# A change to a kernel

A Trainium2 kernel in raw Bass. Each change is traced through the code before it is run; then its result is given, and at the end why.

## The inputs

From the reference program:

~~~python
kernel_name = 'mk_xattn_ffn_d1_seqx_r4_b34ea5'
~~~

The reference program's inputs, by name, type and shape:

~~~text
x: float32 [8, 256, 256]
ctx_1024: float32 [8, 77, 256]
L0_xattn_ln_gamma: float32 [256]
L0_xattn_ln_beta: float32 [256]
L0_xattn_w_q: float32 [256, 1024]
L0_xattn_w_kv: float32 [256, 2048]
L0_xattn_w_out: float32 [1024, 256]
L0_xattn_b_out: float32 [256]
L0_xattn_gate: float32 [1]
L0_ffn_w_gate: int32 [768, 256]
L0_ffn_w_up: int32 [768, 256]
L0_ffn_w_down: int32 [256, 768]
~~~

## The kernel

This version passes the check below. Parts that the changes do not touch are left out, as marked.

~~~python
from contextlib import ExitStack
import concourse.bass as bass
from concourse import mybir
F32 = mybir.dt.float32
F32R = mybir.dt.float32r
I32 = mybir.dt.int32
ACT = mybir.ActivationFunctionType
ALU = mybir.AluOpType
AXIS_X = mybir.AxisListType.X
P = 128
BANK = 512
HEADS = 16
EPS = 1e-5
RSQRT_SEED = 0x5F3759DF
HOISTED = 2
PE_ORDER = "T0 S2 T1 X1T S3 V0 XT G0 G1 T2 G2 S0 T3 G3 G4 V1 G5 S1 O0 O1 D0 D1".split()
DVE_ORDER = "LN1 M2 LN Z2 X1 M3 O0 H0 Z3 H1 H2 M0 H3 H4 O1 H5 M1 Z0 Z1 R0 R1 AG Y0 Y1".split()
ACT_ORDER = "Ta C0 C1 X1 E2 O0 X t0 E3 Tb t1 h0 t2 C2 h1 C3 t3 h2 E0 t4 O1 h3 t5 h4 h5 E1".split()
POOL_ORDER = "P2 Ta X P3 h0 B h1 h2 h3 Tb h4 h5 P0 P1".split()
SP_ORDER = "LN RES V OUT".split()
PE_START = "v0 v2 v1 XT v3 v4 v5 FL S0 v6 S1 v7 v8 v9".split()
ACT_START = "Ta X v3 v2 v1 v5 v4 Tb v6 E0 E1 WO".split()
DVE_START = "F0 LN v0 F2 B0 F1 B2 B1 BC BR M0 M1 Z0 v7 v8 v9 Z1".split()
POOL_START = "XS Ta X Tb P0 P1 WO".split()
ACT_TS = "1 3 4 6 7".split()
WARM_UP = (8, 12, 18, 6)
STATS_PER_JOB = 2
EXACT = 4096.0
QUANT = 1.0 / 127.0
def xattn_ffn_kernel(nc, x, ctx_in, ln_gamma, ln_beta, w_q, w_kv, w_out, b_out, gate,
                     w_gate, w_up, w_down, out):
    B, S, D = x.shape
    K = ctx_in.shape[1]
    INNER = w_q.shape[1]
    DH = INNER // HEADS
    HID = w_gate.shape[0]
    DC = D // P
    NT = S // P
    IC = INNER // P
    FC = HID // P
    HK = HEADS * K
    HG = HEADS // 2
    HB = HG // 2
    CR = B * K
    RC = (CR + P - 1) // P
    HALF = B // 2
    HC = HALF * K
    SCALE = DH ** -0.5
    NU = 2 * NT
    GK = HG * K
    BK = HB * K
    Q = NT * P
    WP = 4
    VS = 4
    LN_STEPS = 2 + 9
    X_STEPS = 4 + 12
# ... lines 57 to 60 left out
    v_scratch = nc.dram_tensor("v_scratch", (CR, INNER), F32, kind="Internal").ap()
    whole, weights_in, parts_in, before_loop = ExitStack(), ExitStack(), ExitStack(), ExitStack()
    with whole:
        def sem(name):
            return whole.enter_context(nc.semaphore(name))
        def sb(name, shape, dt=F32, where=whole):
            return where.enter_context(nc.sbuf_tensor(name, shape, dt))
# ... lines 68 to 74 left out
        tgate = sb("tgate", [P, 1])
# ... lines 76 to 115 left out
        xn = sb("xn", [P, DC, Q])
        xn_hi = sb("xn_hi", [P, DC, Q], F32R)
        xn_lo = sb("xn_lo", [P, DC, Q], F32R)
        probs = sb("probs", [P, NU, GK])
        top = sb("top", [P, NU, HG])
# ... lines 121 to 134 left out
        x2_hi = sb("x2_hi", [P, DC, Q], F32R)
        x2_lo = sb("x2_lo", [P, DC, Q], F32R)
# ... lines 137 to 146 left out
        tmp = sb("tmp", [P, NT])
        spare = sb("spare", [P, 1])
        ps = whole.enter_context(nc.psum_tensor("ps", [P, 8, BANK], F32))
        ps_s = ps[:, 0:4, :].rearrange("p (u r) n -> p u r n", u=2)
        ps_p = ps[:, 4:6, :]
        ps_m = ps[:, 6:8, :]
        s_in = {n: sem(f"in_{n}") for n in "ctx wq wv wo wg wu wd small".split()}
        s_wk = [sem(f"in_wk_{i}") for i in range(WP)]
        s_xs = [sem(f"x_for_stats_{i}") for i in range(2)]
# ... lines 156 to 170 left out
        scores_done, pt_done, pv_done = sem("scores_done"), sem("pt_done"), sem("pv_done")
        xt_done, x2t_done, gu_done = sem("xt_done"), sem("x2t_done"), sem("gu_done")
        down_done, proj_done = sem("down_done"), sem("proj_done")
        max_done, sub_done, sum_done, rec_done = sem("max_done"), sem("sub_done"), sem("sum_done"), sem("rec_done")
        olo_done, x2lo_done, gated, hid_done = sem("olo_done"), sem("x2lo_done"), sem("gated"), sem("hid_done")
# ... lines 176 to 178 left out
        xhat_done, y_done = sem("xhat_done"), sem("y_done")
        exp_done, pt_copied, ohi_done = sem("exp_done"), sem("pt_copied"), sem("ohi_done")
        thi_done, tanh_done, hhi_done = sem("thi_done"), sem("tanh_done"), sem("hhi_done")
        x2hi_done, xn_done, xnhi_done = sem("x2hi_done"), sem("xn_done"), sem("xnhi_done")
        probs_done, tlo_done, hlo_done = sem("probs_done"), sem("tlo_done"), sem("hlo_done")
        xres_biased, xnlo_done = sem("xres_biased"), sem("xnlo_done")
        shared = [n for n in PE_ORDER if n in ("X1T", "XT", "G0", "G1", "G2", "G3", "G4", "G5", "D0", "D1", "O0", "O1")]
        bank = {n: i % 2 for i, n in enumerate(shared)}
        def last_user(b, name):
            at = shared.index(name) - 2
            while at >= 0:
                n, k = shared[at], int(shared[at][1]) if shared[at][1].isdigit() else 0
                if n == "XT" and not (isinstance(b, int) and b >= B - 1):
                    return xn_done, DC * (b + 2)
                if n[0] == "O" and not (isinstance(b, int) and b == B):
                    return x1_done, NT * b + k + 1
                if isinstance(b, int) and b == 0 and n in stand_in:
                    return s_dve, by_dve[stand_in[n]]
                if not (isinstance(b, int) and b == 0):
                    if n == "X1T":
                        return x2lo_done, b
                    if n[0] == "G":
                        return hid_done, FC * (b - 1) + k + 1
                    if n[0] == "D":
                        return y_done, NT * (b - 1) + k + 1
                at -= 2
            return None
        def wait(eng, s, value):
            if isinstance(value, int) and value <= 0:
                return
            eng.wait_ge(s, value)
# ... lines 210 to 218 left out
        stand_in = {n: first_f + i for i, n in enumerate(m for m in PE_ORDER if m == "X1T" or m[0] in "GD")}
        copied_at = {"X1" if n == "X1T" else ("H" if n[0] == "G" else "Y") + n[1]: m for n, m in stand_in.items()}
        jobs += [(w, f) for w in ("wg", "wu", "wd") for f in range(FC // 2)]
        other = 6 + 1 - bank["XT"]
        def banks_of(n):
            j = jobs[n]
            if j[0] == "ctx":
                return [j[1]]
            if j[0] == "k":
                at = 2 * ((j[1] + 1) % 3)
                return [at, at + 1]
            if j[0] == "wq":
                return [6 + j[1] % 2]
            if j[0] == "t":
                at = 2 * ((n - first_t) % 4)
                return [at, at + 1]
            if j[0] == "v":
                return [(4, 5, other)[(n - first_v) % 3]]
            return [6 + bank[{m: n for n, m in stand_in.items()}[n]]]
        def job_of(token):
            if token[0] == "v":
                return first_v + int(token[1:])
        act_t = {first_t + i for i in range(4 * IC) if str(i % 8) in ACT_TS}
        both = [n for n in range(first_t)]
# ... lines 243 to 248 left out
        holder, before = {}, []
# ... lines 250 to 252 left out
        def evacuated(eng, n):
            if n in by_act:
                eng.wait_ge(s_act, by_act[n])
            if n in by_dve:
                eng.wait_ge(s_dve, by_dve[n])
        turn_parity = [0]
        def residual_of(b, ago=0):
            return stream[:, (turn_parity[0] + ago) % 2]
        def last(b):
            return isinstance(b, int) and b == B
        def gate_up_psum(b, f):
            return ps[:, f, :] if last(b) else ps_m[:, bank[f"G{f}"], :]
        def rows(r):
            return min(P, CR - r * P)
        def psum_of(n):
            j, b = jobs[n], banks_of(n)[0]
            if j[0] == "ctx":
                return ps[:, b, 0:DC * P].rearrange("p (c r) -> p c r", c=DC)[:, :, 0:rows(j[1])]
            if j[0] == "v":
                return ps[0:rows(j[1]), b, :]
            if j[0] == "k":
                return ps[:, b:b + 2, 0:HC]
            if j[0] == "t":
                return ps[:, b:b + 2, 0:HC].rearrange("p e (b k) -> p e b k", k=K)
            return ps[:, b, :].rearrange("p (c r) -> p c r", c=2)
        def target(n):
            j = jobs[n]
            if j[0] == "v":
                return v_out[0:rows(j[1]), j[1] % VS, j[2] * BANK:(j[2] + 1) * BANK]
            if j[0] == "wg":
                return wg_t[:, :, j[1] * 2 * P:(j[1] + 1) * 2 * P]
            if j[0] == "wu":
                return wu_t[:, :, j[1] * 2 * P:(j[1] + 1) * 2 * P]
            if j[0] == "wd":
                return wd_t[:, 2 * j[1]:2 * j[1] + 2, :]
            return t_all[:, j[3], j[2] * HALF:(j[2] + 1) * HALF,
                         2 * j[1] * K:2 * (j[1] + 1) * K].rearrange("p b (e k) -> p e b k", e=2)
        def parts(n):
            j = jobs[n]
            if j[0] == "ctx":
                cols = slice(j[1] * P, j[1] * P + rows(j[1]))
                return [(psum_of(n), ct_hi[:, :, cols], ct_lo[:, :, cols])]
            if j[0] == "k":
                return [(psum_of(n), kt_hi[:, j[1], :].rearrange("p (n c) -> p n c", n=2),
                         kt_lo[:, j[1], :].rearrange("p (n c) -> p n c", n=2))]
            pairs = slice(2 * j[1], 2 * j[1] + 2)
            return [(psum_of(n), wqt_hi[:, pairs, :], wqt_lo[:, pairs, :])]
        def rsqrt(step, r, v, half, tmp):
            tt = nc.gpsimd.tensor_tensor
            n = v.shape[1]
            step(tt(half, v, consts[:, 1, 0:n], ALU.mult))
            step(nc.gpsimd.tensor_scalar(r.bitcast(I32), v.bitcast(I32), -0.5, RSQRT_SEED, ALU.mult, ALU.add))
            for _ in range(3):
                step(tt(tmp, r, r, ALU.mult))
                step(tt(tmp, tmp, half, ALU.mult))
                step(tt(tmp, tmp, consts[:, 2, 0:n], ALU.add))
                step(tt(r, tmp, r, ALU.mult))
        def start(order, stages):
            for name in order:
                part, fn, *args = stages.get(name, (None, None))
                if part == "start":
                    fn(*args)
                elif part == "next":
                    fn(0, *args)
                else:
                    stages["job"](job_of(name))
        def batches(eng, order, stages):
            def body(b, now=True, ffn=True, nxt=True, parity=1):
                turn_parity[0] = b % 2 if isinstance(b, int) else parity
                for name in order:
                    part, fn, *args = stages[name]
                    if part == "now" and now:
                        fn(b, *args)
                    if part == "ffn" and ffn:
                        fn(b, *args)
                    if part == "ffn" and not ffn and "fill" in stages:
                        stages["fill"](name)
                    if part == "next" and nxt:
                        fn(b + 1, *args)
            body(0, ffn=False)
            for b in range(1, B - 1):
                body(b)
            body(B - 1, nxt=False)
            body(B, now=False, nxt=False)
        block = whole.enter_context(nc.Block())
        @block.sync
        def _(sp):
            def weights_in_place(i):
                for f in range(FC // 2):
                    evacuated(sp, first_f + i * FC // 2 + f)
                sp.dma_start((wg, wu, wd)[i][:].bitcast(F32), (wg_t, wu_t, wd_t)[i][:]).then_inc(s_wf[i], 16)
            def load_res(b):
                if isinstance(b, int) and b == 0:
                    sp.wait_ge(s_job, last_v + 1)
                if isinstance(b, int) and b == 1:
                    sp.wait_ge(s_wf[0], 16)
                if not (isinstance(b, int) and b < 2):
                    sp.wait_ge(y_out, 16 * (b - 1))
                sp.dma_start(residual_of(b), x_dram[:, b]).then_inc(xres_in, 16)
            def load_ln(n):
                wait(sp, xhat_done, NT * n)
                sp.dma_start(x_ln[:], x_dram[:, n]).then_inc(xln_in, 16)
            def store(b):
                sp.wait_ge(y_done, NT * b)
                sp.dma_start(out_dram[:, b - 1], residual_of(b, 1)).then_inc(y_out, 16)
            def load_v(n):
                if isinstance(n, int) and n == 1:
                    weights_in_place(0)
                    weights_in_place(1)
                    sp.wait_ge(s_vrest, 16 * (RC - 1))
                wait(sp, pv_done, NU * n)
                sp.dma_start(v[:], v_scratch.rearrange("(b k) n -> b k n", k=K)[n]).then_inc(v_in, 16)
                if isinstance(n, int) and n == 1:
                    weights_in_place(2)
            sp.dma_start(ctx_raw[:, 0:RC - 1, :],
                         ctx_rows[0:(RC - 1) * P, :].rearrange("(r p) d -> p r d", p=P)).then_inc(s_in["ctx"], 16)
            sp.dma_start(ctx_raw[0:rows(RC - 1), RC - 1, :], ctx_rows[(RC - 1) * P:CR, :]).then_inc(s_in["ctx"], 16)
            w_kv_rows = w_kv.rearrange("(c p) n -> p c n", p=P)
            for i in range(WP):
                cols = slice(i * INNER // WP, (i + 1) * INNER // WP)
                sp.dma_start(wk_raw[:, :, cols], w_kv_rows[:, :, cols]).then_inc(s_wk[i], 16)
                if i == 0:
                    sp.dma_start(wq_raw[:], w_q.rearrange("(c p) n -> p c n", p=P)).then_inc(s_in["wq"], 16)
            sp.dma_start(wv_raw[:], w_kv_rows[:, :, INNER:2 * INNER]).then_inc(s_in["wv"], 16)
            for name, raw, w in (("wg", wg_raw, w_gate), ("wu", wu_raw, w_up), ("wd", wd_raw, w_down)):
                sp.dma_start(raw[:].bitcast(I32), w.rearrange("(r p) n -> p r n", p=P)).then_inc(s_in[name], 16)
            for b in range(B - 1, -1, -1):
                if b < B - 2:
                    sp.wait_ge(s_stat, NT * (B - 2 - b))
                sp.dma_start((x_hat if b % 2 else x_ln)[:], x_dram[:, b]).then_inc(xln_in if b == 0 else s_xs[b % 2], 16)
            sp.wait_ge(s_job, last_t + 1)
            sp.dma_start(wo_raw[:], w_out.rearrange("(i p) n -> p i n", p=P)).then_inc(s_in["wo"], 16)
            for r in range(RC):
                for n in range(2):
                    evacuated(sp, first_v + 2 * r + n)
                sp.dma_start(v_scratch[r * P:r * P + rows(r), :],
                             v_out[0:rows(r), r % VS, :]).then_inc(s_vfirst if r == 0 else s_vrest, 16)
                if r == 1:
                    sp.wait_ge(s_vfirst, 16)
                    load_v(0)
            batches(sp, SP_ORDER, {"RES": ("now", load_res), "LN": ("next", load_ln),
                                   "OUT": ("ffn", store), "V": ("next", load_v)})
            sp.wait_ge(y_out, 16 * B)
        @block.tensor
        def _(pe):
# ... lines 398 to 471 left out
            def warm_up(at, times):
                for _ in range(times):
                    mm(ps[:, at, 0:P], ident[:], ident[:], start=True, stop=True)
            def transpose_largest():
                pe.wait_ge(s_row, 1)
                evacuated(pe, last_t - 2)
                nc.tensor.transpose(ps[0:1, 3, 0:P], largest_row[:], ident[:]).then_inc(s_rows, 1)
# ... lines 479 to 485 left out
            def claim(b, name):
                if isinstance(b, int) and b < 0:
                    return
                user = last_user(b, name)
                if user:
                    pe.wait_ge(*user)
            def scores(b, u):
# ... lines 493 to 495 left out
                    pe.wait_ge(xnlo_done, b + 1)
                if t == 0:
                    pe.wait_ge(tlo_done, 2 * b + g + 1)
                wait(pe, sub_done, NU * b + u - 1)
                if isinstance(b, int) and b == 0 and u == 1:
                    pe.wait_ge(s_flag, 1)
                qs = slice(t * P, (t + 1) * P)
                for r in range(2):
                    o = ps_s[:, u % 2, r, 0:BK]
                    cols = slice((g * HG + r * HB) * K, (g * HG + (r + 1) * HB) * K)
                    for c in range(DC):
                        mm(o, xn_hi[:, c, qs], t_hi[:, c, cols], start=c == 0, stop=False)
                        mm(o, xn_hi[:, c, qs], t_lo[:, c, cols], start=False, stop=False)
                        ins = mm(o, xn_lo[:, c, qs], t_hi[:, c, cols], start=False, stop=c == DC - 1)
                ins.then_inc(scores_done, 1)
            def transpose_probs(b, g, t):
                u = NT * g + t
                pe.wait_ge(probs_done, NU * b + u + 1)
                if isinstance(b, int) and b == 0 and u == 0:
                    for n in range(last_v - 2, last_v + 1):
                        evacuated(pe, n)
                for q in range(2):
                    m = 2 * t + q
                    if m < 2:
                        wait(pe, olo_done, NU * b + 2 * g + m - 1)
                    else:
                        pe.wait_ge(pt_copied, 8 * b + 4 * g + m - 1)
                    for h in range(HB):
                        hh = q * HB + h
                        ins = nc.tensor.transpose(ps_p[0:K, m % 2, h * P:(h + 1) * P],
                                                  probs[:, u, hh * K:(hh + 1) * K], ident[:])
                    ins.then_inc(pt_done, 1)
            def values(b, g):
                pe.wait_ge(pt_copied, 8 * b + 4 * g + 4)
                if g == 0:
                    pe.wait_ge(v_in, 16 * (b + 1))
                for i in range(2):
                    for pair in range(2):
                        for e in range(2):
                            h = 4 * i + 2 * pair + e
                            gh = g * HG + h
                            ins = mm(ps_p[e * DH:(e + 1) * DH, i, pair * Q:(pair + 1) * Q],
                                     v[:, gh * DH:(gh + 1) * DH], pt[:, h, :], start=True, stop=True)
                    ins.then_inc(pv_done, 1)
            def transpose_x(n):
                pe.wait_ge(xhat_done, NT * (n + 1))
                if isinstance(n, int) and n == 0:
                    evacuated(pe, last_t)
                claim(n - 1, "XT")
                for c in range(DC):
                    for t in range(NT):
                        ins = nc.tensor.transpose(ps_m[:, bank["XT"], c * Q + t * P:c * Q + (t + 1) * P],
                                                  x_hat[:, t, c * P:(c + 1) * P], ident[:])
                ins.then_inc(xt_done, 1)
            def transpose_x1(b):
                if last(b):
                    warm_up(0, WARM_UP[2])
                pe.wait_ge(x1hat_done, NT * b)
                for c in range(DC):
                    for t in range(NT):
                        ins = nc.tensor.transpose(ps_m[:, bank["X1T"], c * Q + t * P:c * Q + (t + 1) * P],
                                                  x1_hat[:, t, c * P:(c + 1) * P], ident[:])
                ins.then_inc(x2t_done, 1)
                if last(b):
                    warm_up(0, WARM_UP[3])
            def whole(ap, general):
                return ap.bitcast(F32) if general else ap
            def gate_up(b, f, general):
                if f == 0:
                    pe.wait_ge(s_wf[0], 16)
                    pe.wait_ge(s_wf[1], 16)
                    pe.wait_ge(x2hi_done, b)
                    pe.wait_ge(x2lo_done, b)
                if not last(b):
# ... lines 570 to 577 left out
            def last_down(general):
                for f in range(FC):
                    pe.wait_ge(hlo_done, FC * (B - 1) + f + 1)
                    for t in range(NT):
                        o = ps_m[:, bank[f"D{t}"], 0:D]
                        ts = slice(t * P, (t + 1) * P)
                        mm(o, whole(h_hi[:, f, ts], general), whole(wd[:, f, :], general), start=f == 0, stop=False)
                        ins = mm(o, whole(h_lo[:, f, ts], general), whole(wd[:, f, :], general), start=False, stop=f == FC - 1)
                        if f == FC - 1:
                            ins.then_inc(down_done, 1)
            def down(b, t, general):
# ... lines 589 to 594 left out
                    pe.wait_ge(hhi_done, FC * b)
                    pe.wait_ge(hlo_done, FC * b)
                claim(b, f"D{t}")
                o = ps_m[:, bank[f"D{t}"], 0:D]
                ts = slice(t * P, (t + 1) * P)
                for f in range(FC):
                    mm(o, whole(h_hi[:, f, ts], general), whole(wd[:, f, :], general), start=f == 0, stop=False)
                    ins = mm(o, whole(h_lo[:, f, ts], general), whole(wd[:, f, :], general), start=False, stop=f == FC - 1)
                ins.then_inc(down_done, 1)
            def project(b, t):
                if isinstance(b, int) and b == 0 and t == 0:
                    pe.wait_ge(s_wol, 1)
                if t == 0:
                    pe.wait_ge(ohi_done, NU * (b + 1))
                    pe.wait_ge(olo_done, NU * (b + 1))
                claim(b, f"O{t}")
                o = ps_m[:, bank[f"O{t}"], 0:D]
                ts = slice(t * P, (t + 1) * P)
                for i in range(IC):
                    mm(o, o_hi[:, i, ts], wo_hi[:, i, :], start=i == 0, stop=False)
# ... lines 615 to 639 left out
        def _(act):
# ... lines 641 to 646 left out
            def copy(n):
                act.wait_ge(s_job, n + 1)
                if n < first_t:
                    for part in parts(n):
                        ins = nc.scalar.copy(part[1], part[0])
                    ins.then_inc(s_act, 1)
                else:
                    if jobs[n][0] == "v" and jobs[n][1] == VS:
                        act.wait_ge(s_vfirst, 16)
                    nc.scalar.copy(target(n), psum_of(n)).then_inc(s_act, 1)
            def wk_part(i):
                cols = slice(i * INNER // WP, (i + 1) * INNER // WP)
                act.wait_ge(s_wk[i], 16)
                nc.scalar.copy(wk_hi[:, :, cols], wk_raw[:, :, cols]).then_inc(s_wkh, 1)
            def wout_hi():
                act.wait_ge(s_in["wo"], 16)
                act.wait_ge(s_job, last_v + 1)
                nc.scalar.copy(wo_hi[:], wo_raw[:]).then_inc(s_woh, 1)
            for n in act_jobs:
                if n < first_v:
# ... lines 667 to 672 left out
                if n == first_t - 1:
                    act.wait_ge(s_in["small"], 64)
                    nc.scalar.activation(tgate[:], tgate[:], ACT.Tanh).then_inc(s_tgate, 1)
            def exponentials(b, u):
                act.wait_ge(sub_done, NU * b + u + 1)
                nc.scalar.activation(probs[:, u, :], probs[:, u, :], ACT.Exp, scale=SCALE).then_inc(exp_done, 1)
            def copy_pt(b, g, t):
                for q in range(2):
                    m = 4 * g + 2 * t + q
                    act.wait_ge(pt_done, 8 * b + m + 1)
                    if t == 0 and q == 0:
                        wait(act, pv_done, NU * b + 2 * g)
                        if isinstance(b, int) and b == 0 and g == 0:
                            act.wait_ge(s_vrest, 16 * (RC - 1))
                    nc.scalar.copy(pt[:, q * HB:(q + 1) * HB, t * P:(t + 1) * P],
                                   ps_p[0:K, m % 2, :].rearrange("k (h q) -> k h q", h=HB)).then_inc(pt_copied, 1)
            def copy_o(b, g):
                for i in range(2):
                    n = 2 * g + i
                    act.wait_ge(pv_done, NU * b + n + 1)
                    if n == 0:
                        wait(act, proj_done, NT * b)
                    nc.scalar.copy(o_hi[:, 2 * n:2 * n + 2, :],
                                   ps_p[:, i, :].rearrange("p (i q) -> p i q", i=2)).then_inc(ohi_done, 1)
            def split_t(n, g):
                if isinstance(n, int) and n == 0:
                    act.wait_ge(s_job, last_t + 1)
                    act.wait_ge(s_dve, max(by_dve[m] for m in by_dve if m <= last_t))
                    act.wait_ge(s_act, max(by_act[m] for m in by_act if m <= last_t))
                if not (isinstance(n, int) and n == 0):
                    act.wait_ge(scores_done, NU * (n - 1) + NT * (g + 1))
                    act.wait_ge(tlo_done, 2 * (n - 1) + g + 1)
                nc.scalar.copy(t_hi[:, :, g * GK:(g + 1) * GK],
                               t_all[:, :, n, g * GK:(g + 1) * GK]).then_inc(thi_done, 1)
            def affine_x(n):
                act.wait_ge(xt_done, n + 1)
                if not (isinstance(n, int) and n == 0):
                    act.wait_ge(xnhi_done, n)
                    act.wait_ge(xnlo_done, n)
                for c in range(DC):
                    nc.scalar.activation(xn[:, c, :], ps_m[:, bank["XT"], c * Q:(c + 1) * Q], ACT.Identity,
                                         scale=gamma[:, c:c + 1], bias=beta[:, c:c + 1]).then_inc(xn_done, 1)
                act.wait_ge(xn_done, DC * (n + 1))
                if not (isinstance(n, int) and n == 0):
                    act.wait_ge(scores_done, NU * n)
                nc.scalar.copy(xn_hi[:], xn[:]).then_inc(xnhi_done, 1)
            def split_x2(b):
                act.wait_ge(x2t_done, b)
                nc.scalar.copy(x2_hi[:], ps_m[:, bank["X1T"], :].rearrange("p (c q) -> p c q", c=DC)).then_inc(x2hi_done, 1)
            def tanh(b, f):
                act.wait_ge(gu_done, FC * (b - 1) + f + 1)
                if f >= 2:
                    act.wait_ge(gated, FC * (b - 1) + f - 1)
                nc.scalar.activation(tanh_g[:, f % 2, :], gate_up_psum(b, f)[:, 0:Q], ACT.Tanh,
                                     scale=QUANT / 2).then_inc(tanh_done, 1)
            def split_h(b, f):
                act.wait_ge(hid_done, FC * (b - 1) + f + 1)
                nc.scalar.copy(h_hi[:, f, :], hid[:, f % 2, :]).then_inc(hhi_done, 1)
            stages = {"X1": ("ffn", split_x2), "X": ("next", affine_x),
                      "Ta": ("next", split_t, 0), "Tb": ("next", split_t, 1)}
# ... lines 733 to 761 left out
            def step(ins):
                steps[0] += 1
                ins.then_inc(s_ln, 1)
                if steps[0] < X_STEPS:
                    pool.wait_ge(s_ln, steps[0])
            def x_scales():
                pool.wait_ge(consts_set, 3)
                pool.wait_ge(s_aggr, B * NT)
                tt = nc.gpsimd.tensor_tensor
                step(nc.gpsimd.tensor_copy(mean1[:], mv1[:, :, 0]))
                step(nc.gpsimd.tensor_scalar(var1[:], mv1[:, :, 1], 1.0 + EPS, EPS * EPS, ALU.mult, ALU.add))
                rsqrt(step, rstd1[:], var1[:], half1[:], tmp1[:])
                assert steps[0] == X_STEPS
            def wout_lo():
                pool.wait_ge(s_woh, 1)
                nc.gpsimd.tensor_tensor(wo_lo[:], wo_raw[:], wo_hi[:].bitcast(F32), ALU.subtract).then_inc(s_wol, 1)
            def normalise(b, u):
                pool.wait_ge(rec_done, NU * b + u + 1)
                p = probs[:, u, :].rearrange("p (h k) -> p h k", k=K)
                nc.gpsimd.tensor_tensor(p, p, total[:, u, :].unsqueeze(2).to_broadcast([P, HG, K]),
                                        ALU.mult).then_inc(probs_done, 1)
            def split_t(n, g):
                pool.wait_ge(thi_done, 2 * n + g + 1)
                cols = slice(g * GK, (g + 1) * GK)
                nc.gpsimd.tensor_tensor(t_lo[:, :, cols], t_all[:, :, n, cols], t_hi[:, :, cols].bitcast(F32),
                                        ALU.subtract).then_inc(tlo_done, 1)
            def split_xn(n):
                pool.wait_ge(xnhi_done, n + 1)
                nc.gpsimd.tensor_tensor(xn_lo[:], xn[:], xn_hi[:].bitcast(F32), ALU.subtract).then_inc(xnlo_done, 1)
            def split_h(b, f):
                pool.wait_ge(hhi_done, FC * (b - 1) + f + 1)
                nc.gpsimd.tensor_tensor(h_lo[:, f, :], hid[:, f % 2, :], h_hi[:, f, :].bitcast(F32),
                                        ALU.subtract).then_inc(hlo_done, 1)
            def bias_x(b):
                if isinstance(b, int) and b == 0:
                    pool.wait_ge(s_bias, 1)
                pool.wait_ge(xres_in, 16 * (b + 1))
                nc.gpsimd.tensor_tensor(residual_of(b), residual_of(b), bias[:].unsqueeze(1).to_broadcast([P, NT, D]),
                                        ALU.add).then_inc(xres_biased, 1)
# ... lines 801 to 810 left out
        def _(dve):
            def copy(n):
                dve.wait_ge(s_job, n + 1)
                if n < first_t:
                    dve.wait_ge(s_act, by_act[n])
                    for psum, hi, lo in parts(n):
                        ins = nc.vector.tensor_tensor(lo, psum, hi.bitcast(F32), ALU.subtract)
                    ins.then_inc(s_dve, 1)
                else:
                    if jobs[n][0] == "v" and jobs[n][1] == VS:
                        dve.wait_ge(s_vfirst, 16)
                    nc.vector.tensor_copy(target(n), psum_of(n)).then_inc(s_dve, 1)
            def stat(i):
                b, t = B - 1 - i // NT, i % NT
                if b == 0:
                    dve.wait_ge(xln_in, 16)
                else:
                    dve.wait_ge(s_xs[b % 2], 16 * ((B - b - 1) // 2 + 1))
                if i >= 2:
                    dve.wait_ge(s_aggr, i - 1)
                nc.vector.bn_stats(stats1[:, i % 2, :], (x_hat if b % 2 else x_ln)[:, t, :]).then_inc(s_stat, 1)
                dve.wait_ge(s_stat, i + 1)
                nc.vector.bn_aggr(mv1[:, NT * b + t, :], stats1[:, i % 2, :]).then_inc(s_aggr, 1)
            def to_float(i):
                name, raw = (("wg", wg_raw), ("wu", wu_raw), ("wd", wd_raw))[i]
                dve.wait_ge(s_in[name], 16)
                nc.vector.tensor_copy(raw[:], raw[:].bitcast(I32)).then_inc(s_float[i], 1)
            def largest_weight(i):
                dve.wait_ge(s_float[i], 1)
                raw = (wg_raw, wu_raw, wd_raw)[i]
                nc.vector.tensor_reduce(largest[:, i:i + 1], raw[:].rearrange("p a b -> p (a b)"), AXIS_X, ALU.max,
                                        apply_absolute_value=True).then_inc(s_large[i], 1)
            def largest_of_partition():
                for s in s_large:
                    dve.wait_ge(s, 1)
                nc.vector.reduce_max(largest_row[:], largest[:], AXIS_X).then_inc(s_row, 1)
            def exactness():
                dve.wait_ge(s_rows, 1)
                nc.vector.reduce_max(largest_of_all[:], ps[0:1, 3, 0:P], AXIS_X).then_inc(s_flag, 1)
                dve.wait_ge(s_flag, 1)
                nc.vector.tensor_scalar(inexact[:], largest_of_all[:], EXACT, None, ALU.is_gt).then_inc(s_flag, 1)
            stats_at = 0
            for n in dve_jobs:
# ... lines 854 to 860 left out
                if n == first_t - 1:
                    dve.wait_ge(s_tgate, 1)
                    nc.vector.tensor_scalar(bias[:], bias[:], tgate[:, 0:1], None, ALU.mult).then_inc(s_bias, 1)
            def maxima(b, u):
                dve.wait_ge(scores_done, NU * b + u + 1)
                s = ps_s[:, u % 2, :, 0:BK].rearrange("p r (h k) -> p r h k", k=K)
                if not (isinstance(b, int) and b == 0):
                    dve.wait_ge(sub_done, NU * (b - 1) + u + 1)
                nc.vector.reduce_max(top[:, u, :].rearrange("p (r h) -> p r h", r=2), s, AXIS_X).then_inc(max_done, 1)
                dve.wait_ge(max_done, NU * b + u + 1)
                if not (isinstance(b, int) and b == 0):
                    dve.wait_ge(pt_done, 8 * (b - 1) + 2 * (u + 1))
                nc.vector.tensor_tensor(
                    probs[:, u, :].rearrange("p (r h k) -> p r h k", r=2, k=K), s,
                    top[:, u, :].rearrange("p (r h) -> p r h", r=2).unsqueeze(3).to_broadcast([P, 2, HB, K]),
                    ALU.subtract).then_inc(sub_done, 1)
            def sums(b, u):
                dve.wait_ge(exp_done, NU * b + u + 1)
                if not (isinstance(b, int) and b == 0):
                    dve.wait_ge(probs_done, NU * (b - 1) + u + 1)
                nc.vector.reduce_sum(total[:, u, :], probs[:, u, :].rearrange("p (h k) -> p h k", k=K),
                                     AXIS_X).then_inc(sum_done, 1)
                dve.wait_ge(sum_done, NU * b + u + 1)
                nc.vector.reciprocal(total[:, u, :], total[:, u, :]).then_inc(rec_done, 1)
            def split_o(b, g):
                for i in range(2):
                    n = 2 * g + i
                    dve.wait_ge(ohi_done, NU * b + n + 1)
                    if n == 0:
                        wait(dve, proj_done, NT * b)
                        if isinstance(b, int) and b == 0:
                            dve.wait_ge(s_wol, 1)
                    nc.vector.tensor_tensor(o_lo[:, 2 * n:2 * n + 2, :],
                                            ps_p[:, i, :].rearrange("p (i q) -> p i q", i=2),
                                            o_hi[:, 2 * n:2 * n + 2, :].bitcast(F32), ALU.subtract).then_inc(olo_done, 1)
            def split_x2(b):
                dve.wait_ge(x2hi_done, b)
                nc.vector.tensor_tensor(x2_lo[:], ps_m[:, bank["X1T"], :].rearrange("p (c q) -> p c q", c=DC),
                                        x2_hi[:].bitcast(F32), ALU.subtract).then_inc(x2lo_done, 1)
            def hidden(b, f):
                n = FC * (b - 1) + f
                dve.wait_ge(tanh_done, n + 1)
                if f >= 2:
                    dve.wait_ge(hlo_done, n - 1)
                nc.vector.scalar_tensor_tensor(hid[:, f % 2, :], tanh_g[:, f % 2, :], 1.0,
                                               gate_up_psum(b, f)[:, 0:Q], ALU.add, ALU.mult).then_inc(gated, 1)
                dve.wait_ge(gated, n + 1)
                nc.vector.tensor_tensor(hid[:, f % 2, :], hid[:, f % 2, :], gate_up_psum(b, f)[:, Q:2 * Q],
                                        ALU.mult).then_inc(hid_done, 1)
            def normalise_x(n):
                if isinstance(n, int) and n == 0:
                    dve.wait_ge(s_ln, X_STEPS)
                dve.wait_ge(xln_in, 16 * (n + 1))
                if not (isinstance(n, int) and n == 0):
                    dve.wait_ge(xt_done, n)
                for t in range(NT):
                    col = NT * n + t
                    at = slice(col, col + 1) if isinstance(n, int) else bass.ds(col, 1)
                    nc.vector.tensor_scalar(x_hat[:, t, :], x_ln[:, t, :], mean1[:, at], rstd1[:, at],
                                            ALU.subtract, ALU.mult).then_inc(xhat_done, 1)
            def result(b, t):
                dve.wait_ge(down_done, NT * (b - 1) + t + 1)
                x1 = residual_of(b, 1)[:, t, :]
                nc.vector.scalar_tensor_tensor(x1, ps_m[:, bank[f"D{t}"], 0:D], 0.5 * QUANT ** 3, x1, ALU.mult, ALU.add).then_inc(y_done, 1)
            def residual(b, t):
                dve.wait_ge(proj_done, NT * b + t + 1)
                if t == 0:
                    dve.wait_ge(xres_biased, b + 1)
                x1 = residual_of(b)[:, t, :]
                nc.vector.scalar_tensor_tensor(x1, ps_m[:, bank[f"O{t}"], 0:D], tgate[:, 0:1], x1,
                                               ALU.mult, ALU.add).then_inc(x1_done, 1)
                dve.wait_ge(x1_done, NT * b + t + 1)
                nc.vector.bn_stats(stats[:, t, :], x1).then_inc(stat_done, 1)
            def aggregate(b):
                dve.wait_ge(stat_done, NT * (b + 1))
                nc.vector.memset(spare[:], 0.0).then_inc(spare_cleared, 1)
                for t in range(NT):
                    nc.vector.bn_aggr(mv[:, t, :], stats[:, t, :]).then_inc(aggr_done, 1)
                norm_scale(b)
# ... lines 940 to 942 left out
                def step(ins):
                    done[0] += 1
                    ins.then_inc(ln_step, 1)
                    if done[0] < LN_STEPS * (b + 1):
                        dve.wait_ge(ln_step, done[0])
# ... lines 948 to 955 left out
            def normalise_x1(b):
                dve.wait_ge(ln_step, LN_STEPS * (b + 1))
                for t in range(NT):
                    nc.vector.tensor_scalar(x1_hat[:, t, :], residual_of(b, 1)[:, t, :], mv[:, t, 0:1], rstd[:, t:t + 1],
                                            ALU.subtract, ALU.mult).then_inc(x1hat_done, 1)
# ... lines 961 to 980 left out
_INS = ["x", "ctx_1024", "L0_xattn_ln_gamma", "L0_xattn_ln_beta", "L0_xattn_w_q", "L0_xattn_w_kv",
        "L0_xattn_w_out", "L0_xattn_b_out", "L0_xattn_gate", "L0_ffn_w_gate", "L0_ffn_w_up", "L0_ffn_w_down"]
def kernel(**inputs):
# ... lines 984 to 988 left out
    for name in _INS:
        a = np.ascontiguousarray(inputs[name])
        arrays[f"in_{name}"] = a
        args.append(nc.dram_tensor(f"in_{name}", a.shape, mybir.dt.from_np(a.dtype), kind="ExternalInput").ap())
    shape = arrays["in_x"].shape
    args.append(nc.dram_tensor("out", shape, F32, kind="ExternalOutput").ap())
# ... lines 995 to 998 left out
~~~

## The check

Each version is built for the chip and then run in the instruction-level simulator with its race detector on. The run must end, and the outputs must be finite and agree with the reference within bounds. A version can fail by a data race, a semaphore race, a deadlock, NaN or inf, wrong values, a read of memory that it has not written, or a refusal by the build. The simulator fills memory that was never written with NaN and refuses most reads of bytes that still belong to an earlier tile. The race detector takes semaphore waits and drains, with what follows from them, as order. Queue order serves between TensorE's matmuls and transposes, except in the row-tile case below; on another engine it does not order a compute instruction's write after an earlier compute instruction's read, whatever the distance. It also counts as data races, when nothing orders them, two engines on one PSUM bank and 32-partition quadrant, reads included; two matmuls from different row tiles of one tiling mode into one bank and quadrant; and two Pool instructions in which different Q7 cores both read or both write the same 16 partitions, the cores being counted from each operand's start partition. A wait on an engine's compute instruction covers its earlier compute instructions. Most reads of SBUF or PSUM bytes last written under another tensor's name are refused, padding included.

## Change 1, to the kernel above

~~~diff
--- before.py
+++ after.py
@@ -13,11 +13,14 @@
 EPS = 1e-5
 RSQRT_SEED = 0x5F3759DF
 HOISTED = 2
-PE_ORDER = "T0 S2 T1 X1T S3 V0 XT G0 G1 T2 G2 S0 T3 G3 G4 V1 G5 S1 O0 O1 D0 D1".split()
-DVE_ORDER = "LN1 M2 LN Z2 X1 M3 O0 H0 Z3 H1 H2 M0 H3 H4 O1 H5 M1 Z0 Z1 R0 R1 AG Y0 Y1".split()
-ACT_ORDER = "Ta C0 C1 X1 E2 O0 X t0 E3 Tb t1 h0 t2 C2 h1 C3 t3 h2 E0 t4 O1 h3 t5 h4 h5 E1".split()
-POOL_ORDER = "P2 Ta X P3 h0 B h1 h2 h3 Tb h4 h5 P0 P1".split()
-SP_ORDER = "LN RES V OUT".split()
+MISC_BANKS = (6, 7, 3)
+SCORE_BANKS = (0, 1, 2)
+LAST_BANKS = (0, 1, 2, 4, 5, 6)
+PE_ORDER = "T0 S2 T1 X1T S3 V0 XT G0 G1 G2 T2 G3 S0 T3 G4 G5 V1 S1 O0 O1 D0 D1".split()
+DVE_ORDER = "LN1 M2 LN Z2 X1 M3 O0 H0 Z3 H1 H2 M0 H3 H4 O1 Z0 H5 M1 R0 Z1 R1 AG Y0 Y1".split()
+ACT_ORDER = "Ta C0 C1 E2 X1 O0 X t0 t1 E3 t2 h0 C2 Tb t3 h1 C3 h2 t4 E0 h3 O1 h4 t5 h5 E1".split()
+POOL_ORDER = "P2 Ta X h0 P3 B h1 h2 h3 h4 Tb P0 h5 P1".split()
+SP_ORDER = "RES V LN OUT".split()
 PE_START = "v0 v2 v1 XT v3 v4 v5 FL S0 v6 S1 v7 v8 v9".split()
 ACT_START = "Ta X v3 v2 v1 v5 v4 Tb v6 E0 E1 WO".split()
 DVE_START = "F0 LN v0 F2 B0 F1 B2 B1 BC BR M0 M1 Z0 v7 v8 v9 Z1".split()
@@ -147,9 +150,7 @@
         tmp = sb("tmp", [P, NT])
         spare = sb("spare", [P, 1])
         ps = whole.enter_context(nc.psum_tensor("ps", [P, 8, BANK], F32))
-        ps_s = ps[:, 0:4, :].rearrange("p (u r) n -> p u r n", u=2)
         ps_p = ps[:, 4:6, :]
-        ps_m = ps[:, 6:8, :]
         s_in = {n: sem(f"in_{n}") for n in "ctx wq wv wo wg wu wd small".split()}
         s_wk = [sem(f"in_wk_{i}") for i in range(WP)]
         s_xs = [sem(f"x_for_stats_{i}") for i in range(2)]
@@ -183,9 +184,9 @@
         probs_done, tlo_done, hlo_done = sem("probs_done"), sem("tlo_done"), sem("hlo_done")
         xres_biased, xnlo_done = sem("xres_biased"), sem("xnlo_done")
         shared = [n for n in PE_ORDER if n in ("X1T", "XT", "G0", "G1", "G2", "G3", "G4", "G5", "D0", "D1", "O0", "O1")]
-        bank = {n: i % 2 for i, n in enumerate(shared)}
+        bank = {n: MISC_BANKS[i % len(MISC_BANKS)] for i, n in enumerate(shared)}
         def last_user(b, name):
-            at = shared.index(name) - 2
+            at = shared.index(name) - len(MISC_BANKS)
             while at >= 0:
                 n, k = shared[at], int(shared[at][1]) if shared[at][1].isdigit() else 0
                 if n == "XT" and not (isinstance(b, int) and b >= B - 1):
@@ -201,7 +202,7 @@
                         return hid_done, FC * (b - 1) + k + 1
                     if n[0] == "D":
                         return y_done, NT * (b - 1) + k + 1
-                at -= 2
+                at -= len(MISC_BANKS)
             return None
         def wait(eng, s, value):
             if isinstance(value, int) and value <= 0:
@@ -219,7 +220,7 @@
         stand_in = {n: first_f + i for i, n in enumerate(m for m in PE_ORDER if m == "X1T" or m[0] in "GD")}
         copied_at = {"X1" if n == "X1T" else ("H" if n[0] == "G" else "Y") + n[1]: m for n, m in stand_in.items()}
         jobs += [(w, f) for w in ("wg", "wu", "wd") for f in range(FC // 2)]
-        other = 6 + 1 - bank["XT"]
+        other = MISC_BANKS[0]
         def banks_of(n):
             j = jobs[n]
             if j[0] == "ctx":
@@ -234,7 +235,7 @@
                 return [at, at + 1]
             if j[0] == "v":
                 return [(4, 5, other)[(n - first_v) % 3]]
-            return [6 + bank[{m: n for n, m in stand_in.items()}[n]]]
+            return [bank[{m: n for n, m in stand_in.items()}[n]]]
         def job_of(token):
             if token[0] == "v":
                 return first_v + int(token[1:])
@@ -258,10 +259,12 @@
         turn_parity = [0]
         def residual_of(b, ago=0):
             return stream[:, (turn_parity[0] + ago) % 2]
+        def score_bank(b, u, r):
+            return SCORE_BANKS[(2 * NU * b + 2 * u + r) % len(SCORE_BANKS)]
         def last(b):
             return isinstance(b, int) and b == B
         def gate_up_psum(b, f):
-            return ps[:, f, :] if last(b) else ps_m[:, bank[f"G{f}"], :]
+            return ps[:, LAST_BANKS[f], :] if last(b) else ps[:, bank[f"G{f}"], :]
         def rows(r):
             return min(P, CR - r * P)
         def psum_of(n):
@@ -350,7 +353,9 @@
                     sp.wait_ge(y_out, 16 * (b - 1))
                 sp.dma_start(residual_of(b), x_dram[:, b]).then_inc(xres_in, 16)
             def load_ln(n):
-                wait(sp, xhat_done, NT * n)
+                if n >= B:
+                    return
+                sp.wait_ge(xhat_done, NT * n)
                 sp.dma_start(x_ln[:], x_dram[:, n]).then_inc(xln_in, 16)
             def store(b):
                 sp.wait_ge(y_done, NT * b)
@@ -390,7 +395,8 @@
                 if r == 1:
                     sp.wait_ge(s_vfirst, 16)
                     load_v(0)
-            batches(sp, SP_ORDER, {"RES": ("now", load_res), "LN": ("next", load_ln),
+            load_ln(1)
+            batches(sp, SP_ORDER, {"RES": ("now", load_res), "LN": ("next", lambda n: load_ln(n + 1)),
                                    "OUT": ("ffn", store), "V": ("next", load_v)})
             sp.wait_ge(y_out, 16 * B)
         @block.tensor
@@ -496,18 +502,18 @@
                     pe.wait_ge(xnlo_done, b + 1)
                 if t == 0:
                     pe.wait_ge(tlo_done, 2 * b + g + 1)
-                wait(pe, sub_done, NU * b + u - 1)
                 if isinstance(b, int) and b == 0 and u == 1:
                     pe.wait_ge(s_flag, 1)
                 qs = slice(t * P, (t + 1) * P)
                 for r in range(2):
-                    o = ps_s[:, u % 2, r, 0:BK]
+                    o = ps[:, score_bank(b, u, r), 0:BK]
+                    wait(pe, sub_done, 2 * NU * b + 2 * u + r + 1 - len(SCORE_BANKS))
                     cols = slice((g * HG + r * HB) * K, (g * HG + (r + 1) * HB) * K)
                     for c in range(DC):
                         mm(o, xn_hi[:, c, qs], t_hi[:, c, cols], start=c == 0, stop=False)
                         mm(o, xn_hi[:, c, qs], t_lo[:, c, cols], start=False, stop=False)
                         ins = mm(o, xn_lo[:, c, qs], t_hi[:, c, cols], start=False, stop=c == DC - 1)
-                ins.then_inc(scores_done, 1)
+                    ins.then_inc(scores_done, 1)
             def transpose_probs(b, g, t):
                 u = NT * g + t
                 pe.wait_ge(probs_done, NU * b + u + 1)
@@ -544,7 +550,7 @@
                 claim(n - 1, "XT")
                 for c in range(DC):
                     for t in range(NT):
-                        ins = nc.tensor.transpose(ps_m[:, bank["XT"], c * Q + t * P:c * Q + (t + 1) * P],
+                        ins = nc.tensor.transpose(ps[:, bank["XT"], c * Q + t * P:c * Q + (t + 1) * P],
                                                   x_hat[:, t, c * P:(c + 1) * P], ident[:])
                 ins.then_inc(xt_done, 1)
             def transpose_x1(b):
@@ -553,7 +559,7 @@
                 pe.wait_ge(x1hat_done, NT * b)
                 for c in range(DC):
                     for t in range(NT):
-                        ins = nc.tensor.transpose(ps_m[:, bank["X1T"], c * Q + t * P:c * Q + (t + 1) * P],
+                        ins = nc.tensor.transpose(ps[:, bank["X1T"], c * Q + t * P:c * Q + (t + 1) * P],
                                                   x1_hat[:, t, c * P:(c + 1) * P], ident[:])
                 ins.then_inc(x2t_done, 1)
                 if last(b):
@@ -579,7 +585,7 @@
                 for f in range(FC):
                     pe.wait_ge(hlo_done, FC * (B - 1) + f + 1)
                     for t in range(NT):
-                        o = ps_m[:, bank[f"D{t}"], 0:D]
+                        o = ps[:, bank[f"D{t}"], 0:D]
                         ts = slice(t * P, (t + 1) * P)
                         mm(o, whole(h_hi[:, f, ts], general), whole(wd[:, f, :], general), start=f == 0, stop=False)
                         ins = mm(o, whole(h_lo[:, f, ts], general), whole(wd[:, f, :], general), start=False, stop=f == FC - 1)
@@ -595,7 +601,7 @@
                     pe.wait_ge(hhi_done, FC * b)
                     pe.wait_ge(hlo_done, FC * b)
                 claim(b, f"D{t}")
-                o = ps_m[:, bank[f"D{t}"], 0:D]
+                o = ps[:, bank[f"D{t}"], 0:D]
                 ts = slice(t * P, (t + 1) * P)
                 for f in range(FC):
                     mm(o, whole(h_hi[:, f, ts], general), whole(wd[:, f, :], general), start=f == 0, stop=False)
@@ -608,7 +614,7 @@
                     pe.wait_ge(ohi_done, NU * (b + 1))
                     pe.wait_ge(olo_done, NU * (b + 1))
                 claim(b, f"O{t}")
-                o = ps_m[:, bank[f"O{t}"], 0:D]
+                o = ps[:, bank[f"O{t}"], 0:D]
                 ts = slice(t * P, (t + 1) * P)
                 for i in range(IC):
                     mm(o, o_hi[:, i, ts], wo_hi[:, i, :], start=i == 0, stop=False)
@@ -674,7 +680,7 @@
                     act.wait_ge(s_in["small"], 64)
                     nc.scalar.activation(tgate[:], tgate[:], ACT.Tanh).then_inc(s_tgate, 1)
             def exponentials(b, u):
-                act.wait_ge(sub_done, NU * b + u + 1)
+                act.wait_ge(sub_done, 2 * (NU * b + u + 1))
                 nc.scalar.activation(probs[:, u, :], probs[:, u, :], ACT.Exp, scale=SCALE).then_inc(exp_done, 1)
             def copy_pt(b, g, t):
                 for q in range(2):
@@ -700,7 +706,7 @@
                     act.wait_ge(s_dve, max(by_dve[m] for m in by_dve if m <= last_t))
                     act.wait_ge(s_act, max(by_act[m] for m in by_act if m <= last_t))
                 if not (isinstance(n, int) and n == 0):
-                    act.wait_ge(scores_done, NU * (n - 1) + NT * (g + 1))
+                    act.wait_ge(scores_done, 2 * (NU * (n - 1) + NT * (g + 1)))
                     act.wait_ge(tlo_done, 2 * (n - 1) + g + 1)
                 nc.scalar.copy(t_hi[:, :, g * GK:(g + 1) * GK],
                                t_all[:, :, n, g * GK:(g + 1) * GK]).then_inc(thi_done, 1)
@@ -710,15 +716,15 @@
                     act.wait_ge(xnhi_done, n)
                     act.wait_ge(xnlo_done, n)
                 for c in range(DC):
-                    nc.scalar.activation(xn[:, c, :], ps_m[:, bank["XT"], c * Q:(c + 1) * Q], ACT.Identity,
+                    nc.scalar.activation(xn[:, c, :], ps[:, bank["XT"], c * Q:(c + 1) * Q], ACT.Identity,
                                          scale=gamma[:, c:c + 1], bias=beta[:, c:c + 1]).then_inc(xn_done, 1)
                 act.wait_ge(xn_done, DC * (n + 1))
                 if not (isinstance(n, int) and n == 0):
-                    act.wait_ge(scores_done, NU * n)
+                    act.wait_ge(scores_done, 2 * NU * n)
                 nc.scalar.copy(xn_hi[:], xn[:]).then_inc(xnhi_done, 1)
             def split_x2(b):
                 act.wait_ge(x2t_done, b)
-                nc.scalar.copy(x2_hi[:], ps_m[:, bank["X1T"], :].rearrange("p (c q) -> p c q", c=DC)).then_inc(x2hi_done, 1)
+                nc.scalar.copy(x2_hi[:], ps[:, bank["X1T"], :].rearrange("p (c q) -> p c q", c=DC)).then_inc(x2hi_done, 1)
             def tanh(b, f):
                 act.wait_ge(gu_done, FC * (b - 1) + f + 1)
                 if f >= 2:
@@ -862,18 +868,22 @@
                     dve.wait_ge(s_tgate, 1)
                     nc.vector.tensor_scalar(bias[:], bias[:], tgate[:, 0:1], None, ALU.mult).then_inc(s_bias, 1)
             def maxima(b, u):
-                dve.wait_ge(scores_done, NU * b + u + 1)
-                s = ps_s[:, u % 2, :, 0:BK].rearrange("p r (h k) -> p r h k", k=K)
-                if not (isinstance(b, int) and b == 0):
-                    dve.wait_ge(sub_done, NU * (b - 1) + u + 1)
-                nc.vector.reduce_max(top[:, u, :].rearrange("p (r h) -> p r h", r=2), s, AXIS_X).then_inc(max_done, 1)
-                dve.wait_ge(max_done, NU * b + u + 1)
-                if not (isinstance(b, int) and b == 0):
+                half = 2 * (NU * b + u)
+                psum = [ps[:, score_bank(b, u, r), 0:BK].rearrange("p (h k) -> p h k", k=K) for r in range(2)]
+                heads = [slice(r * HB, (r + 1) * HB) for r in range(2)]
+                for r in range(2):
+                    dve.wait_ge(scores_done, half + r + 1)
+                    if b > 0:
+                        dve.wait_ge(sub_done, half + r + 1 - 2 * NU)
+                    nc.vector.reduce_max(top[:, u, heads[r]], psum[r], AXIS_X).then_inc(max_done, 1)
+                if b > 0:
                     dve.wait_ge(pt_done, 8 * (b - 1) + 2 * (u + 1))
-                nc.vector.tensor_tensor(
-                    probs[:, u, :].rearrange("p (r h k) -> p r h k", r=2, k=K), s,
-                    top[:, u, :].rearrange("p (r h) -> p r h", r=2).unsqueeze(3).to_broadcast([P, 2, HB, K]),
-                    ALU.subtract).then_inc(sub_done, 1)
+                for r in range(2):
+                    dve.wait_ge(max_done, half + r + 1)
+                    nc.vector.tensor_tensor(
+                        probs[:, u, r * BK:(r + 1) * BK].rearrange("p (h k) -> p h k", k=K), psum[r],
+                        top[:, u, heads[r]].unsqueeze(2).to_broadcast([P, HB, K]),
+                        ALU.subtract).then_inc(sub_done, 1)
             def sums(b, u):
                 dve.wait_ge(exp_done, NU * b + u + 1)
                 if not (isinstance(b, int) and b == 0):
@@ -895,7 +905,7 @@
                                             o_hi[:, 2 * n:2 * n + 2, :].bitcast(F32), ALU.subtract).then_inc(olo_done, 1)
             def split_x2(b):
                 dve.wait_ge(x2hi_done, b)
-                nc.vector.tensor_tensor(x2_lo[:], ps_m[:, bank["X1T"], :].rearrange("p (c q) -> p c q", c=DC),
+                nc.vector.tensor_tensor(x2_lo[:], ps[:, bank["X1T"], :].rearrange("p (c q) -> p c q", c=DC),
                                         x2_hi[:].bitcast(F32), ALU.subtract).then_inc(x2lo_done, 1)
             def hidden(b, f):
                 n = FC * (b - 1) + f
@@ -921,13 +931,13 @@
             def result(b, t):
                 dve.wait_ge(down_done, NT * (b - 1) + t + 1)
                 x1 = residual_of(b, 1)[:, t, :]
-                nc.vector.scalar_tensor_tensor(x1, ps_m[:, bank[f"D{t}"], 0:D], 0.5 * QUANT ** 3, x1, ALU.mult, ALU.add).then_inc(y_done, 1)
+                nc.vector.scalar_tensor_tensor(x1, ps[:, bank[f"D{t}"], 0:D], 0.5 * QUANT ** 3, x1, ALU.mult, ALU.add).then_inc(y_done, 1)
             def residual(b, t):
                 dve.wait_ge(proj_done, NT * b + t + 1)
                 if t == 0:
                     dve.wait_ge(xres_biased, b + 1)
                 x1 = residual_of(b)[:, t, :]
-                nc.vector.scalar_tensor_tensor(x1, ps_m[:, bank[f"O{t}"], 0:D], tgate[:, 0:1], x1,
+                nc.vector.scalar_tensor_tensor(x1, ps[:, bank[f"O{t}"], 0:D], tgate[:, 0:1], x1,
                                                ALU.mult, ALU.add).then_inc(x1_done, 1)
                 dve.wait_ge(x1_done, NT * b + t + 1)
                 nc.vector.bn_stats(stats[:, t, :], x1).then_inc(stat_done, 1)
~~~

### Trace

1. The diff in order.
- Constants and orders: `MISC_BANKS` (6, 7, 3), `SCORE_BANKS` (0, 1, 2), `LAST_BANKS` (0, 1, 2, 4, 5, 6); five turn orders rewritten, start orders kept.
- `ps_s` and `ps_m` go; `bank` now holds absolute banks; `last_user` steps by 3.
- `other`, `banks_of`: bank numbers of jobs.
- `score_bank`, `gate_up_psum`: new indexing.
- SP: `load_ln` runs one batch further ahead, with an extra `load_ln(1)` before the turns.
- `scores`, `maxima`, `exponentials`, `split_t`, `affine_x`: `scores_done`, `sub_done`, `max_done` count halves.
- The rest: `ps_m[:, bank..]` becomes `ps[:, bank..]`.

2. Bank table. `shared` becomes X1T, XT, G0 to G5, O0, O1, D0, D1. Banks: X1T 6, XT 7, G0 3, G1 6, G2 7, G3 3, G4 6, G5 7, O0 3, O1 6, D0 7, D1 3. Twelve names over three banks repeat evenly in each turn. Scores hold 0 to 2 and `ps_p` holds 4 and 5, so in a normal turn the three groups are disjoint.

3. Are the claims right for a middle turn b?
- G1 looks back to X1T: `x2lo_done, b`, after ACT's read too, since DVE waits `x2hi_done`.
- G2 to XT: `xn_done, DC * (b + 2)`.
- G3, G4, G5 to G0, G1, G2: `hid_done`, and `hidden` itself waits `tanh_done`.
- O0, O1 to G3, G4. D0 to G5. D1 to O0: `x1_done, NT * b + 1`.
- X1T, XT and G0 get None. X1T follows O1 of the last turn: `x1hat_done` comes after that turn's R1 on DVE. XT follows D0: `xhat_done` comes from LN, later on DVE than Y0. G0 follows D1: `x2lo_done` is later than Y1.
- In turn B-1 XT does not run, so G2 finds no user; D0 of turn B-2 is covered by the wait on `x1hat_done`.

4. Turn 0 puts weight jobs in place of X1T, G and D. Bank 3 first serves `ps[0:1, 3, 0:P]` of the largest weight. Can the G0 job overwrite it before DVE has read it? `scores(0, 1)` still does `pe.wait_ge(s_flag, 1)`, and the job is issued after that on the PE; `s_flag` follows DVE's read of bank 3.
The X1T job in bank 6 follows v8 (`other` is 6, the same number as before, 6 + 1 - 1 there). G2's job follows XT(1) and `last_user(0, "G2")` gives `xn_done`; D1's follows O0 with `x1_done` 1; the others give `s_dve` of the earlier stand-in. `job` is left out, so how it calls these is not seen. The older layout also had a job (G1) behind XT and needed the same mechanism. The order of X1, H0 to H5, Y0, Y1 on DVE is unchanged.
XT(1) follows XT(0) in bank 7: the PE has waited `xnlo_done` for batch 0, which follows ACT's reads.

5. Score halves. Half i = 8b + 2u + r (NU = 4 with NT = 2) lies in bank i % 3. Start: halves 0, 1 in banks 0, 1; half 2 in bank 2; half 3 in bank 0, waiting `sub_done` >= 1. Generally the wait is i + 1 - 3, the end of half i - 3, which is the previous holder. Subtractions come in half order because M0, M1, M2, M3 do.
Does `maxima` needing both halves before subtracting close a cycle? Half 2u + 1 waits for the count 2u - 1, so only the first half of u - 1. S1's second half needs only M0, which comes after S0. No cycle there.
The first banks were used by t jobs; `tlo_done` follows `split_t(0)`, which waits for all t evacuations.

6. Counts of the three semaphores. `exponentials`: 2 * (NU*b + u + 1), both halves subtracted. `split_t`: 2 * (NU*(n-1) + NT*(g+1)); for n = 1, g = 0 it is 4, halves of u = 0, 1. `affine_x`: 2*NU*n. `maxima` waits `sub_done` half + r + 1 - 8 before rewriting `top`, and `max_done` half + r + 1 before reading it. `probs` overwrite keeps `pt_done`. The slice `r * BK` splits GK = 2*BK exactly; `top` slices hold HB columns each. DVE takes one PSUM input and one SBUF input, reads fp32, writes SBUF: legal.

7. SP. `load_ln(1)` waits `xhat_done` NT, from DVE's start order, independent of later SP work. Turn 0: RES(0), V(1), then `load_ln(2)` waiting `xhat_done` 2*NT, from LN in turn 0. V(1) waits for the evacuations through D1's job at the end of turn 0; does turn 0 need `load_ln(2)`? LN there is `normalise_x(1)`, fed by `load_ln(1)`. Turn b: LN needs the load issued in turn b - 1, after V(b), which needs V1 of that turn. RES comes first in its turn and, from turn 2 on, needs `y_out` from the previous turn's OUT. The last call is `load_ln(B)`, which returns; loads 1 to B - 1 are issued once each. `xln_in` for n cannot be raised before DVE has consumed n - 1, so no two fills mix.

8. Deadlock walk over a middle turn with the new orders. T0 and S2 need the previous turn only. C0 follows Ta', which needs S0, S1 of the previous turn. T1 needs C0. S3's second half needs M2, second on DVE after LN1. LN' frees XT'. E2 follows M2; Z2 follows E2; ACT X1, DVE X1 follow, freeing G0, G1. ACT O0 needs V0; X' needs XT' and S3; then G2 passes. M3, DVE O0, t0, H0: T2 has `olo_done` and P2. t1, E3, t2 (H0's `gated`) then h0; Z3, H1. H2 needs Pool h0, which stands before P3. G3 needs H0. S0' needs Ta', X' on Pool, both early, and M3.

9. Second half. C2 after T2, t3 needs H1, h1, T3 needs P3 and C2, C3, h2 needs H2. G5 needs H2, before M0' on DVE. t4 needs H2. E0' needs M0'. H3 needs Pool h1, behind B, which needs RES. H4 needs Pool h2. ACT O1 stands behind h3 (H3) and needs V1, which needs C3. DVE O1, Z0' follow E0'. H5 needs t5, behind h4, and Pool h3. Pool P0' needs Z0'; h5 follows. M1' needs S1', which needs M0' only. R0, Z1' (E1' behind h5), R1, Y0, Y1. D0 needs Pool h5. All closes without a ring.

10. Last turn. Gate and up use 0, 1, 2, 4, 5, 6; D0 is 7, D1 is 3, disjoint. f = 5 takes bank 6, where X1T(B) lies: f = 0 waits `x2hi_done` and `x2lo_done`, so it has been read. Warm-up in bank 0 follows all subtractions through `probs_done`. `last_down` starts in 7 and 3: D0 and D1 of turn B - 1 were read before `x1hat_done`. Banks 4 and 5 were released by `ohi_done`, `olo_done` before `project`. PSUM collisions go by bank and quadrant, as the Trainium skill states, and every cross-engine reuse found has a wait.

11. Left-out lines: parts of `gate_up`, `down`, `project`, `scores`, `job`. A use of `ps_m` there would fail, but nothing printed shows one. No SBUF is added.

12. Forecast: no fault found. The riskiest new access is the use of bank 3 by the G0 job after the largest-weight transpose, closed by `pe.wait_ge(s_flag, 1)`; next, gate 5 in bank 6, closed by `pe.wait_ge(x2lo_done, b)`. A pass is expected.

Verdict before the run: it passes the check (chance of passing: 88 in 100).

### Result

The version passed the check. It also gave the right result on a Trainium2 chip.

## Why change 1 passed

A near version failed with a data race:

~~~text
PsumBankConflict: PSUM bank conflict (core 0): PE WRITE(ps) and the earlier Activation READ(ps) both use PSUM bank 3, partitions 0-31, and nothing orders them: the earlier instruction is Activation instruction #318 and engine PE is only synchronized with Activation instructions through #317.
Prior Instruction I-5881 : ACT Activation wait:S[gated]>=44 out=[dt.float32@tanh_g_set+256:[[512, 128], [1, 256]]] in=[dt.float32@ps_set+1536:[[4096, 128], [1, 256]], 0, 0.003937007874015748, 0] func=ActivationFunctionType.Tanh  update:S[tanh_done]++1
[cut]
~~~

From that version to this one:

~~~diff
--- before.py
+++ after.py
@@ -16,4 +16,5 @@
 MISC_BANKS = (6, 7, 3)
 SCORE_BANKS = (0, 1, 2)
+LAST_BANKS = (0, 1, 2, 4, 5, 6)
 PE_ORDER = "T0 S2 T1 X1T S3 V0 XT G0 G1 G2 T2 G3 S0 T3 G4 G5 V1 S1 O0 O1 D0 D1".split()
 DVE_ORDER = "LN1 M2 LN Z2 X1 M3 O0 H0 Z3 H1 H2 M0 H3 H4 O1 Z0 H5 M1 R0 Z1 R1 AG Y0 Y1".split()
@@ -264,5 +265,5 @@
             return isinstance(b, int) and b == B
         def gate_up_psum(b, f):
-            return ps[:, f, :] if last(b) else ps[:, bank[f"G{f}"], :]
+            return ps[:, LAST_BANKS[f], :] if last(b) else ps[:, bank[f"G{f}"], :]
         def rows(r):
             return min(P, CR - r * P)
~~~

The easiest place to break is the last turn. There `last_down` writes D0 and D1 as soon as one `hlo_done` arrives, while later gate-up tiles are still being read. The new `bank` gives D0 bank 7 and D1 bank 3, and `LAST_BANKS = (0, 1, 2, 4, 5, 6)` keeps all six gate-up tiles off both.

The near version kept `ps[:, f, :]`, so tile 3 lay in bank 3. Its message fits: input offset 1536 is 3 × 512, and the wait `gated` >= 44 is `FC * (b - 1) + f - 1` with FC 6, b 8, f 3. In `ACT_ORDER` the last turn runs t2, h0, t3. `last_down` at f = 0 waits `hlo_done`, which follows h0's `hhi_done`, so PE is ordered after h0 (#317) and not after t3 (#318). The PE write is likely D1's first matmul; the message does not name it.

The deciding rule, in the message and in the Trainium skill's PSUM page, is that two engines on one bank and quadrant need an order, whatever the columns. In the older kernel's last turn tiles used 0 to 5 and D used 6 and 7, so there they never met. Tile 5 now shares bank 6 with X1T, which `pe.wait_ge(x2lo_done, b)` covers.

The trace in hindsight. Step 10 decided it: it sets tiles 0, 1, 2, 4, 5, 6 against D0 in 7 and D1 in 3, the very pair the near version got wrong, though step 12 names other places as riskiest. Step 4 is false in "Bank 3 first serves `ps[0:1, 3, 0:P]`": the t jobs take banks 2 and 3 whenever `(n - first_t) % 4` is 1, and `transpose_largest` waits `evacuated(pe, last_t - 2)` for that. Its "follows v8" omits the closing line, the T0 wait on `last_v - 2` to `last_v`. Steps 4 and 11 lean on the unseen `job`, and 10 and 11 on a partly printed `gate_up`; the pass settles that no `ps_m` is left in an unprinted line that runs.

To carry over. When a change moves accumulators to other PSUM banks, recheck every separate bank table, such as a last-iteration special case, against the new banks, asking for each pair which wait orders the write after the last reader.
